# A change to a kernel

A Trainium2 kernel in raw Bass. Each change is traced through the code before it is run; then its result is given, and at the end why.

## The inputs

The reference program's inputs, by name, type and shape:

~~~text
L0_attn_x: float32 [2, 1024, 128]
L0_attn_w_qkv: float32 [384, 128]
L0_attn_w_out: float32 [128, 128]
L0_ffn_gate_W: float32 [128, 8]
L0_ffn_gate_b: float32 [8]
L0_ffn_W1: float32 [8, 128, 256]
L0_ffn_b1: float32 [8, 256]
L0_ffn_W2: float32 [8, 256, 128]
L0_ffn_b2: float32 [8, 128]
L0_ffn_ln_gamma: float32 [128]
L0_ffn_ln_beta: float32 [128]
~~~

## The kernel

This version passes the check below. Parts that the changes do not touch are left out, as marked.

~~~python
import concourse.bass as bass
from concourse import mybir
from contextlib import ExitStack
def preln_block_kernel(nc, x, wqkvT, woT, gateW, gateb, W1, W2, bias, gamma, beta,
                       ident, identb, kconst, qconst, maxsel, prefmask, prefmaskT,
                       headsel, selgrp, upper, onesb, upto, steps, out):
    fp32 = mybir.dt.float32
    bf16 = mybir.dt.bfloat16
    i32 = mybir.dt.int32
    ALU = mybir.AluOpType
    ACT = mybir.ActivationFunctionType
    AX = mybir.AxisListType
    D = 128
    NH, HD = 16, 8
    SEQ = 1024
    W, PRE = 64, 16
    ST = 512
    NS = 4
    NT = ST // 128
    NC = ST // W
    NB = NS // 2
    BT = SEQ // 128
    E, HID = 8, 256
    NBLK = BT + E - 1
    CH = 5
    NCH = NBLK // CH
    NPROD = 6
    ROWS = NPROD * HD
    MROW = ROWS + 1
    NU = NT * 5
    EPS = 1e-5
    SCALE = float(HD) ** -0.5
    XM = 64
    QPUT = [(0, 0, 3, 1), (1, 3, 5, 1), (2, 5, 6, 1)]
    KPUT = [(0, 1, 6, 2), (1, 2, 5, 2), (2, 0, 1, 1)]
    qd = nc.dram_tensor("qstack", [NS, NH, HD, NPROD, ST], bf16).ap()
    kd = nc.dram_tensor("kstack", [NB, NH, HD, NPROD, SEQ], bf16).ap()
    xs = [nc.dram_tensor(f"slots_in{b}", [NBLK * 128, D], fp32).ap() for b in range(NB)]
    ys = [nc.dram_tensor(f"slots_out{i}", [NBLK * 128, D], fp32).ap() for i in range(2 * NB)]
    ctx = ExitStack()
    with ctx:
        def sb(name, shape, dt=fp32):
            return ctx.enter_context(nc.sbuf_tensor(name, shape, dt))
        def sem(name):
            return ctx.enter_context(nc.semaphore(name))
        wqkv_s = sb("wqkv_s", [128, 3 * D])
        wo_s = sb("wo_s", [128, D])
        gw_s = sb("gw_s", [128, E])
# ... lines 49 to 81 left out
        bst = scr[:, :, :].rearrange("p a t -> p (a t)").rearrange("p (t d) -> p t d", d=D)
        xnT = sb("xnT", [128, 2, XM + ST])
        kf = sb("kf", [128, ST])
        qf = sb("qf", [128, 2, ST])
        parts = sb("parts", [128, 2, 3, ST], bf16)
        kp = parts[:, 0]
# ... lines 88 to 90 left out
        xg = sb("xg", [128, 8, PRE])
        kg = sb("kg", [128, 2, NH, PRE])
        vg = sb("vg", [128, 2, 4, 4, 32])
        vaug = sb("vaug", [128, 2, 2, NT, NH, HD + 1])
        QS = sb("QS", [128, 2, NH, ST], bf16)
        KS = sb("KS", [128, 2, NH, NC, 2 * W], bf16)
# ... lines 97 to 102 left out
        PG = pgx[:, 0:2 * ST].rearrange("p (g t) -> p g t", g=2)
        xns = [a.rearrange("p (t d) -> p t d", t=NT) for a in (PG[:, 0, :], PG[:, 1, :], qr, qr)]
        xin = pgx[:, :].rearrange("p (a j d) -> p a j d", a=2, j=CH)
        PT = sb("PT", [128, 2, NH, W])
# ... lines 107 to 109 left out
        qc_s = early[:, 4 * ST:5 * ST]
        oS = sb("oS", [128, 2, 4, 256])
        rden = sb("rden", [128, 2, NH])
        otok = sb("otok", [128, 2, NH, HD])
        oT = sb("oT", [128, 2, D])
        xn2 = sb("xn2", [128, NS, NT, D])
# ... lines 116 to 140 left out
        eb = sb("eb", [128, NB, 2, 16], i32)
        xT = oS[:, 0, 0, :].rearrange("p (a m) -> p a m", a=2)
        hs = oS[:, 0, 1:3, :]
        hT = oS[:, 1, 0:2, :]
        yb = ptf[:, 0:2 * CH * D].rearrange("p (a j d) -> p a j d", a=2, j=CH)
        pb = [ctx.enter_context(nc.psum_tensor(f"bank{i}", [128, 512], fp32)) for i in range(2)]
        ring = ctx.enter_context(nc.psum_tensor("ring", [128, 4, 512], fp32))
        pa = [ctx.enter_context(nc.psum_tensor(f"aux{i}", [128, 512], fp32)) for i in range(2)]
# ... lines 149 to 156 left out
        ORDER = ["L0", "L1", "A0", "A1", "L2", "C0", "D0", "A2", "E0", "L3", "D1", "A3", "E1", "D2", "E2",
                 "D3", "E3", "G1", "R0", "M0", "M1", "N0", "N1"]
        GATHERS = ["M0", "M1", "N0", "N1"]
        def run(**stages):
            for st in ORDER:
                if st[0] in stages:
                    stages[st[0]](int(st[1]))
# ... lines 164 to 180 left out
        def stage_before(st):
            i = ORDER.index(st) - 1
            while ORDER[i][0] in "LMN":
                i -= 1
            return ORDER[i]
        def done(kind, st):
            return sum(q[0] == kind for q in ORDER[:ORDER.index(st)])
        def rows_stored(eng, i):
            end = NCH * (i + 1)
            eng.wait_ge(s["ys_wr0"], 16 * ((end + 1) // 2))
            eng.wait_ge(s["ys_wr1"], 16 * (end // 2))
        def aux_bank(n, u):
            return [pa[0], pa[1], ring[:, 0], ring[:, 1], ring[:, 2], ring[:, 3]][u % 6] if n == 0 else pa[u % 2]
        def y_bank(i):
            return pb[0] if i < SHARE else pb[i % 2]
        def gate_bank(n):
            return pa[1] if n < NS - 1 else pb[1]
        def count_bank(b):
            bank = pa[0] if b == 0 else pb[1]
            return bank[:, 0:BT * 2 * E], bank[:, BT * 2 * E:(BT + 1) * 2 * E]
        def units_at(n, c):
            first = 0 if n == 0 else 1
            return range(NU * max(c - first, 0) // (NC - first), NU * max(c + 1 - first, 0) // (NC - first))
        ALL = NBLK * 2 * NB
        GATE_STEP, EX_STEP, COUNT_STEP = 1, 6, 5
        LENT = 10
        SHARE = 5
        def token_copy(eng, copy, i):
            eng.wait_ge(s["xT_ps"], i + 1)
            if i >= 2:
                eng.wait_ge(s["hm_ps"], i - 1)
            copy(xT[:, i % 2, :], pa[i % 2][:, 0:128]).then_inc(s["xT_ok"], 1)
        def hidden_copy(eng, copy, i):
            eng.wait_ge(s["hT_ps"], i + 1)
            if i >= 2:
                eng.wait_ge(s["y_ps"], i - 1)
            copy(hT[:, i % 2, :], ring[:, 2 + i % 2, 0:HID]).then_inc(s["hT_ok"], 1)
        xv = x.rearrange("(s t p) d -> s p t d", t=NT, p=128)
        ov = out.rearrange("(s t p) d -> s p t d", t=NT, p=128)
        @block.sync
        def _(sp):
            sp.dma_start(x_s[:, 0], xv[0]).then_inc(s["x_in0"], 16)
            sp.dma_start(id_s[:, :], ident).then_inc(s["i_in"], 16)
            for dst, src in ((wqkv_s[:, :], wqkvT), (hsel_s[:, :], headsel), (gsel_s[:, :], selgrp),
                             (wo_s[:, :], woT), (bias_s[:, :], bias)):
                sp.dma_start(dst, src).then_inc(s["w_in"], 16)
            for n in range(1, NS):
                sp.dma_start(x_s[:, n], xv[n]).then_inc(s[f"x_in{n}"], 16)
            def stacks(n):
                slot, b, c0 = n % 2, n // 2, (n % 2) * ST
                sp.wait_ge(s["kparts"], n + 1)
                for p, j0, j1, dj in KPUT:
# ... lines 233 to 246 left out
                for c in range(NC):
                    if c == 2:
                        sp.wait_ge(s["qd_wr"], 48 * (n + 1))
                        if n < 2:
                            sp.wait_ge(s["st_init"], 2 * n + 2)
                        sp.dma_start(QS[0:ROWS, slot, :, :], qd[n].rearrange("h d j t -> (d j) h t"))\
                            .then_inc(s[f"qs_in{slot}"], 16)
                        sp.dma_start(QS[MROW:MROW + 2, slot, :, :],
                                     qconst[MROW:MROW + 2, None, :].broadcast_to((2, NH, ST))).then_inc(s[f"qs_in{slot}"], 16)
                    if c0 + c == 0:
                        src, dst = kv[:, :, 0:W], KS[0:ROWS, slot, :, c, W:2 * W]
                    else:
                        src, dst = kv[:, :, c0 + (c - 1) * W:c0 + (c + 1) * W], KS[0:ROWS, slot, :, c, :]
                    sp.dma_start(dst, src).then_inc(s[f"ks_in{slot}{c // 2}"], 16)
            def maxima(n):
                sp.wait_ge(s["mhl"], 2 * (n + 1))
                sp.dma_start(QS[MROW:MROW + 1, n % 2, :, :], mh[:, :]).then_inc(s["m_in"], 16)
                sp.dma_start(QS[MROW + 1:MROW + 2, n % 2, :, :], ml[:, :]).then_inc(s["m_in"], 16)
# ... lines 265 to 273 left out
            def slots_and_biases():
                sp.wait_ge(s["bp_ok"], 1)
                for p in range(3):
                    sp.dma_start(bpart[p:p + 1, :, :].rearrange("o a c -> o (a c)"), bp[:, p, :])\
                        .then_inc(s["bp_in"], 16)
                sp.wait_ge(s["zs_ok"], 1)
                for b in range(NB):
                    sp.dma_start(xs[b].rearrange("(j p) d -> p j d", p=128),
                                 zero_s[:, None, :].broadcast_to((128, NBLK, D))).then_inc(s["zs_wr"], 16)
            def late_loads():
                for dst, src in fs:
                    sp.dma_start(dst, src).then_inc(s["f_in"], 16)
            def D_(n):
                if n == 0:
                    sp.wait_ge(s["m_in"], 32)
                    late_loads()
                    slots_and_biases()
                if n + 1 < NS:
                    maxima(n + 1)
            def R_(_):
                for K in range(NCH * 2 * NB):
                    i, k = K // NCH, K % NCH
                    sp.wait_ge(s[f"xs_wr{i}"], 16 * BT)
                    if K < 2:
                        sp.wait_ge(s["pv_ok"], NC * NS)
                    else:
                        sp.wait_ge(s["xT_ps"], CH * (K - 1))
                    sp.dma_start(xin[:, K % 2], xs[i % NB].rearrange("(k j p) d -> k p j d", j=CH, p=128)[k])\
                        .then_inc(s[f"xin_in{K % 2}"], 16)
            def N_(b):
                for n in (2 * b, 2 * b + 1):
                    sp.wait_ge(s["outs_ok"], n + 1)
                    sp.dma_start(ov[n], xn2[:, n]).then_inc(s["out_wr"], 16)
# ... lines 307 to 309 left out
        def _(pool):
            count = [0]
            def link(ins):
                count[0] += 1
                ins.then_inc(s["pchain"], 1)
                pool.wait_ge(s["pchain"], count[0])
            nc.gpsimd.memset(half_s[:, :], -0.5).then_inc(s["vones"], 1)
            nc.gpsimd.memset(xnT[:, 0, 0:XM], 0.0).then_inc(s["vones"], 1)
            nc.gpsimd.memset(zero_row, 0.0).then_inc(s["zs_ok"], 1)
            pool.wait_ge(s["vones"], 2)
            def inv_std(var_ok, n, done, count=None, mv=mv, rstd=rstd):
                pool.wait_ge(s[var_ok], count or n + 1)
                link(nc.gpsimd.tensor_scalar(veps[:, :], mv[:, :, 1], EPS, None, ALU.add))
                nc.gpsimd.tensor_tensor(rstd[:, :], veps[:, :], half_s[:, :], ALU.pow).then_inc(s[done], 1)
            def L_(n):
                inv_std("stats", n, "rstd_ok")
                if n == 0:
                    nc.gpsimd.memset(vg[:], 0.0).then_inc(s["vones"], 1)
                    nc.gpsimd.memset(vaug[:], 1.0).then_inc(s["vones"], 1)
            def A_(n):
                pool.wait_ge(s["qh_ok"], n + 1)
                q = qf[:, n % 2, :]
                nc.gpsimd.tensor_tensor(qr, q, qp[:, 0, :], ALU.subtract).then_inc(s["qr_ok"], 1)
                pool.wait_ge(s["qm_ok"], n + 1)
                nc.gpsimd.tensor_tensor(qp[:, 2, :], qr, qp[:, 1, :], ALU.subtract)\
                    .then_inc(s["qparts"], 1)
            def E_(n):
                inv_std("stats2", n, "rstd2_ok")
                if n == 0:
                    pool.wait_ge(s["f_in"], 12 * 16)
                pool.wait_ge(s["xn2_ok"], NT * (n + 1))
                nc.gpsimd.tensor_tensor(x_s[:, n], x_s[:, n], bet_s[:, None, :].broadcast_to((128, NT, D)), ALU.add)\
                    .then_inc(s["xb_ok"], 1)
            def scatter(b, r, t, rows):
                nc.gpsimd.indirect_dma_start(
                    out=xs[b], out_offset=bass.IndirectOffsetOnAxis(ap=pos[:, b, t, r:r + 1], axis=0),
                    in_=rows, in_offset=None).then_inc(s[f"xs_wr{NB * r + b}"], 16)
            def G_(b):
                pool.wait_ge(s["pos_ok"], b + 1)
                pool.wait_ge(s["zs_wr"], 16 * NB)
                for t in range(BT):
                    scatter(b, 0, t, xn2[:, 2 * b + t // NT, t % NT, :])
# ... lines 352 to 364 left out
            def M_(b):
                gathers(f"M{b}", b, 0)
                for t in range(BT):
                    if t % NT == 0:
                        pool.wait_ge(s["bst_ok"], 2 * b + t // NT + 1)
                    scatter(b, 1, t, bst[:, t, :])
            def N_(b):
                gathers(f"N{b}", b, 1)
                for n in (2 * b, 2 * b + 1):
                    inv_std("stats3", n, "rstd3_ok", 2 * (n + 1), mv3[:, n % 2], rstd3[:, n % 2])
                    if b == 0:
                        finish(n)
            def finish(n):
                z = xn2[:, n]
                pool.wait_ge(s["rstd3_ok"], n + 1)
                pool.wait_ge(s["z_ok"], n + 1)
                link(nc.gpsimd.tensor_tensor(z, z, rstd3[:, n, :, None].broadcast_to((128, NT, D)), ALU.mult))
                nc.gpsimd.tensor_tensor(z, z, x_s[:, n], ALU.add).then_inc(s["outs_ok"], 1)
            def D_(n):
                if n == NS - 1:
                    G_(0)
            run(L=L_, A=A_, D=D_, E=E_, G=G_, M=M_, N=N_)
        @block.scalar
        def _(act):
# ... lines 389 to 392 left out
            def turned_tokens(n):
                slot = n % 2
                act.wait_ge(s["xnT_ps"], n + 1)
                if n == 0:
                    act.wait_ge(s["vones"], 2)
                if n >= 2:
                    act.wait_ge(s["v_ps"], 2 * (n - 1))
                if slot == 0:
                    if n >= 2:
                        act.wait_ge(s["v_ps"], 2 * n)
                        act.wait_ge(s["xg_ok"], n // 2)
                    nc.scalar.copy(xnT[:, 1, 0:XM], pa[1][:, ST - XM:ST]).then_inc(s["xnT_ok"], 1)
                nc.scalar.copy(xnT[:, slot, XM:XM + ST], pa[1][:, :]).then_inc(s["xnT_ok"], 1)
            def A_(n):
                slot = n % 2
                if n < 2:
                    turned_tokens(n)
                act.wait_ge(s["k_ps"], n + 1)
                if n >= 1:
                    act.wait_ge(s["kparts"], n)
                if done("E", f"A{n}"):
                    act.wait_ge(s["lg_ps"], done("E", f"A{n}"))
                nc.scalar.copy(kf[:, :], ring[:, 0, :]).then_inc(s["kf_ok"], 1)
                if n >= 1:
                    act.wait_ge(s["kd_wr"], 48 * n)
                nc.scalar.copy(kp[:, 0, :], ring[:, 0, :]).then_inc(s["kh_ok"], 1)
                act.wait_ge(s["q_ps"], n + 1)
                if n >= 2:
                    act.wait_ge(s["pg_ps"], 2 * (n - 1))
                    act.wait_ge(s["qparts"], n - 1)
                nc.scalar.mul(qf[:, slot, :], ring[:, 1, :], SCALE).then_inc(s["qf_ok"], 1)
                if n >= 1:
                    act.wait_ge(s["qd_wr"], 48 * n)
                nc.scalar.mul(qp[:, 0, :], ring[:, 1, :], SCALE).then_inc(s["qh_ok"], 1)
                if n == 0:
                    act.wait_ge(s["vones"], 4)
                if n >= 2:
                    act.wait_ge(s["pv_ok"], NC * (n - 1))
                for k in range(2):
                    act.wait_ge(s["v_ps"], 2 * n + k + 1)
                    nc.scalar.copy(vaug[:, slot, k, :, :, 0:HD],
                                   ring[:, 2 + k, :].rearrange("p (t h d) -> p t h d", t=NT, d=HD))\
                        .then_inc(s["v_ok"], 1)
                act.wait_ge(s["qr_ok"], n + 1)
                nc.scalar.copy(qp[:, 1, :], qr).then_inc(s["qm_ok"], 1)
            def D_(n):
                for g in range(2):
                    act.wait_ge(s["pg_ps"], 2 * n + g + 1)
                    if n >= 1 and g == 0:
                        act.wait_ge(s["pv_ok"], NC * n)
                    nc.scalar.activation(PG[:, g, :], pa[g][:, :], ACT.Exp).then_inc(s["pg_ok"], 1)
                for c in range(NC):
                    i = NC * n + c
                    act.wait_ge(s["s2_ps"], i + 1)
                    if i >= 2:
                        act.wait_ge(s["pv_ok"], i - 1)
                    nc.scalar.activation(PT[:, i % 2].rearrange("p (g h) q -> p g (h q)", g=2),
                                         ring[:, 2 * (i % 2):2 * (i % 2) + 2, :], ACT.Exp)\
                        .then_inc(s["pt_ok"], 1)
                    if c == 1 and n >= 1:
                        gate_operand(n - 1)
                    if c % 4 == 0 and c > 0:
                        output(n, c // 4 - 1)
                    if n == NS - 1 and c == 1:
                        G_(0)
                if n + 2 < NS:
                    turned_tokens(n + 2)
                output(n, 1)
            def output(n, hf):
                act.wait_ge(s["pv_ok"], NC * n + 4 * (hf + 1))
                if n >= 1 and hf == 0:
                    act.wait_ge(s["oT_ps"], NT * n)
                nc.scalar.copy(oS[:, hf, 0:2], pb[0][:, :].rearrange("p (g q) -> p g q", g=2))\
                    .then_inc(s["oS_ok"], 1)
            def E_(n):
                for t in range(NT):
                    i = NT * n + t
                    act.wait_ge(s["o2_ps"], i + 1)
                    if i >= 2:
                        act.wait_ge(s["att_ps"], i - 1)
                    nc.scalar.copy(oT[:, i % 2, :], ring[:, t, 0:D]).then_inc(s["oT_ok"], 1)
            def gate_operand(n):
                act.wait_ge(s["xn2T_ps"], n + 1)
                if n >= 1:
                    act.wait_ge(s["lg_ps"], n)
                act.wait_ge(s["kparts"], min(n + 3, NS))
                nc.scalar.copy(xn2T[:, :], gate_bank(n)[:, :]).then_inc(s["xn2T_ok"], 1)
            def G_(b):
                act.wait_ge(s["dif_ok"], b + 1)
                nc.scalar.activation(ex[:, :, :], dif[:, :, :], ACT.Exp).then_inc(s["ex_ok"], 1)
            def R_(_):
                for st in range(ALL + 3):
                    if st == GATE_STEP + 1:
                        gate_operand(3)
                    if st == EX_STEP:
                        G_(1)
                    i = st - 3
                    if i >= 0:
                        K = i // CH
                        act.wait_ge(s["y_ps"], i + 1)
                        if K >= 2 and i % CH == 0:
                            act.wait_ge(s[f"ys_wr{K % 2}"], 16 * (K // 2))
                        nc.scalar.copy(yb[:, K % 2, i % CH, :], y_bank(i)[:, 0:D]).then_inc(s["yb_ok"], 1)
                        if i % CH == CH - 1:
                            act.wait_ge(s["yb_ok"], CH * (K + 1))
                            act.dma_start(ys[K // NCH].rearrange("(k j p) d -> k p j d", j=CH, p=128)[K % NCH],
                                          yb[:, K % 2]).then_inc(s[f"ys_wr{K % 2}"], 16)
                    i = st - 2
                    if 0 <= i < LENT:
                        hidden_copy(act, nc.scalar.copy, i)
                    i = st - 1
                    if 0 <= i < ALL:
                        act.wait_ge(s["hm_ps"], i + 1)
                        if i >= 2:
                            act.wait_ge(s["hT_ps"], i - 1)
                        nc.scalar.activation(hs[:, i % 2, :], ring[:, i % 2, 0:HID], ACT.Relu)\
                            .then_inc(s["hs_ok"], 1)
                    if st < LENT:
                        token_copy(act, nc.scalar.copy, st)
            run(A=A_, D=D_, E=E_, R=R_)
        @block.tensor
        def _(pe):
            mm = nc.tensor.matmul
            def turn_tokens(n):
                pe.wait_ge(s["xn_ok"], NT * (n + 1))
                for t in range(NT):
                    last = nc.tensor.transpose(pa[1][:, t * 128:(t + 1) * 128], xns[n][:, t, :], id_s[:, :])
                last.then_inc(s["xnT_ps"], 1)
            def A_(n):
                slot = n % 2
                if n == 0:
                    pe.wait_ge(s["i_in"], 16)
                if n == 1:
                    pe.wait_ge(s["xnT_ok"], 2)
                if n < 2:
                    turn_tokens(n)
                if n >= 1:
                    psum_read(pe, stage_before(f"A{n}"), ring_only=True)
                pe.wait_ge(s["xnT_ok"], n + 1 + n // 2 + 1)
                if n == 0:
                    pe.wait_ge(s["w_in"], 5 * 16)
                xt = xnT[:, slot, XM:XM + ST]
                mm(ring[:, 0, :], wqkv_s[:, D:2 * D], xt, start=True, stop=True).then_inc(s["k_ps"], 1)
                mm(ring[:, 1, :], wqkv_s[:, 0:D], xt, start=True, stop=True).then_inc(s["q_ps"], 1)
                for k in range(2):
                    for t in range(NT):
                        c = t * 128 + (XM if k == 0 else 0)
                        last = mm(ring[:, 2 + k, t * 128:(t + 1) * 128], xnT[:, slot, c:c + 128],
                                  wqkv_s[:, 2 * D:3 * D], start=True, stop=True)
                    last.then_inc(s["v_ps"], 1)
                if slot == 0:
                    pe.wait_ge(s["xg_ok"], n // 2 + 1)
                    pe.wait_ge(s["kh_ok"], n + 1)
                    mm(ring[:, 0, 0:D], xg[:, :, :].rearrange("p a k -> p (a k)"), wqkv_s[:, 2 * D:3 * D],
                       start=True, stop=True).then_inc(s["vg_ps"], 1)
            def unit(n, u):
                slot, b, t, g = n % 2, n // 2, u // 5, u % 5
                i = NU * n + u
                banks = 6 if n == 0 else 2
                if u >= banks or n >= 1:
                    pe.wait_ge(s["max_ok"], i + 1 - banks)
                dst = aux_bank(n, u)
                if g == 0:
                    pe.wait_ge(s[f"ks_in{slot}{t}"], 32 * (b + 1))
                if g < 4:
                    for hh in range(4):
                        for p in range(2):
                            c, h = 2 * t + p, 4 * g + hh
                            last = mm(dst[W * p:W * (p + 1), hh * 128:(hh + 1) * 128],
                                      QS[:, slot, h, c * W:(c + 1) * W], KS[:, slot, h, c, :],
                                      start=(hh == 0), stop=True, skip_group_check=True)
                else:
                    first = slot == 0 and t == 0
                    last = mm(dst[:, 0:NH * PRE], qf[:, slot, t * 128:(t + 1) * 128],
                              kg[:, b].rearrange("p h k -> p (h k)"), start=True, stop=not first)
                    if first:
                        last = mm(dst[:, 0:NH * PRE], idb_s[:, :], pm_s[:, :], start=False, stop=True)
                last.then_inc(s["s1_ps"], 1)
            def operands(n):
                if n == 0:
                    pe.wait_ge(s["c_in"], 96)
                pe.wait_ge(s[f"qs_in{n % 2}"], 32 * (n // 2 + 1))
                pe.wait_ge(s["kg_ok"], n // 2 + 1)
            def turn_maxima(n):
                pe.wait_ge(s["mt_ok"], n + 1)
                for t in range(NT):
                    last = nc.tensor.transpose(pa[0][0:NH, t * 128:(t + 1) * 128], mt[:, t, :], id_s[:, :])
                last.then_inc(s["mT_ps"], 1)
            def C_(n):
                psum_read(pe, stage_before(f"C{n}"))
                operands(n)
                for u in range(NU):
                    unit(n, u)
                turn_maxima(n)
            def D_(n):
                slot, b = n % 2, n // 2
                psum_read(pe, stage_before(f"D{n}"))
                pe.wait_ge(s["mhl"], 2 * (n + 1))
                pe.wait_ge(s["vg_ok"], 2 * (b + 1))
                pe.wait_ge(s["v_ok"], 2 * (n + 1))
                for g in range(2):
                    mm(pa[g][:, :], kg[:, b, 8 * g:8 * g + 8].rearrange("p h k -> p (h k)"), qf[:, slot, :],
                       start=True, stop=False)
                    mm(pa[g][:, :], msel_s[:, g, :], mh[:, :], start=False, stop=False)
                    if slot == 0:
                        mm(pa[g][:, 0:PRE], pmT_s[:, :], idb_s[:, 0:PRE], start=False, stop=False)
                    mm(pa[g][:, :], msel_s[:, g, :], ml[:, :], start=False, stop=True).then_inc(s["pg_ps"], 1)
                pe.wait_ge(s["m_in"], 32 * (n + 1))
                def scores(c):
                    i = NC * n + c
                    if i >= 2:
                        pe.wait_ge(s["pt_ok"], i - 1)
                    for h in range(NH):
                        last = mm(ring[:, 2 * (i % 2) + h // 8, (h % 8) * W:(h % 8 + 1) * W],
                                  KS[:, slot, h, c, :], QS[:, slot, h, c * W:(c + 1) * W],
                                  start=(h % 8 == 0), stop=True, skip_group_check=True)
                    last.then_inc(s["s2_ps"], 1)
                def values(c):
                    i = NC * n + c
                    pe.wait_ge(s["pt_ok"], i + 1)
                    if c % 4 == 0:
                        if i >= 4:
                            pe.wait_ge(s["oS_ok"], i // 2)
                        for g in range(4):
                            mm(pb[g // 2][:, (g % 2) * 256:(g % 2 + 1) * 256],
                               vg[:, b, g].rearrange("p i e -> p (i e)"),
                               PG[:, g // 2, (c // 4) * 256:(c // 4 + 1) * 256],
                               start=(g % 2 == 0), stop=True, skip_group_check=True)
                    for h in range(NH):
                        g, q = h // 4, h % 4
                        col = (g % 2) * 256 + (c % 4) * W
                        last = mm(pb[g // 2][32 * q:32 * q + HD + 1, col:col + W],
                                  vaug[:, slot, 0 if c % 2 else 1, c // 2, h, :], PT[:, i % 2, h, :],
                                  start=False, stop=True, skip_group_check=True)
                    last.then_inc(s["pv_ok"], 1)
                scores(0)
                pe.wait_ge(s["pg_ok"], 2 * (n + 1))
                for c in range(NC):
                    if c + 1 < NC:
                        scores(c + 1)
                    if n >= 1 and c == 1:
                        gate_logits(n - 1)
                        values(c)
                        pe.wait_ge(s["lg_ok"], n)
                    if n + 1 < NS:
                        if c == (0 if n == 0 else 1):
                            operands(n + 1)
                        todo = list(units_at(n, c))
                        for u in todo[:2]:
                            unit(n + 1, u)
                    if n == 0 or c != 1:
                        values(c)
                    if n + 1 < NS:
                        for u in todo[2:]:
                            unit(n + 1, u)
                    if n >= 1 and c == 0:
                        if n == NS - 1:
                            G_(0)
                        turn_gate_operand(n - 1)
                if n + 2 < NS:
                    pe.wait_ge(s["max_ok"], NU * (n + 2))
                    turn_tokens(n + 2)
                if n + 1 < NS:
                    turn_maxima(n + 1)
            def E_(n):
                pe.wait_ge(s["oS_ok"], 4 * (n + 1))
                pe.wait_ge(s["pt_ok"], NC * (n + 1))
                after = stage_before(f"E{n}")
                if after[0] == "A":
                    m = int(after[1])
                    pe.wait_ge(s["xnT_ok"], m + 1 + m // 2 + 1)
                for t in range(NT):
                    i = NT * n + t
                    if t >= 2:
                        pe.wait_ge(s["otok_ok"], i - 1)
                    if t == 1:
                        if n + 1 < NS:
                            pe.wait_ge(s["mhl"], 2 * (n + 2))
                        else:
                            pe.wait_ge(s["pos_ok"], 1)
                    for g in range(4):
                        last = nc.tensor.transpose(pa[1 - t % 2][:, g * 128:(g + 1) * 128],
                                                   oS[:, t // 2, g, (t % 2) * 128:(t % 2 + 1) * 128], id_s[:, :])
                    last.then_inc(s["oT_ps"], 1)
                    if t == 1 and after[0] == "A":
                        psum_read(pe, after)
                    if t >= 1:
                        back(i - 1)
                    if t >= 2:
                        project(i - 2)
                back(NT * n + 3)
                project(NT * n + 2)
                project(NT * n + 3)
            def turn_gate_operand(n):
                for t in range(NT):
                    pe.wait_ge(s["xn2_ok"], NT * n + t + 1)
                    last = nc.tensor.transpose(gate_bank(n)[:, t * 128:(t + 1) * 128], xn2[:, n, t, :], id_s[:, :])
                last.then_inc(s["xn2T_ps"], 1)
            def gate_logits(n):
                pe.wait_ge(s["xn2T_ok"], n + 1)
                if n == 0:
                    pe.wait_ge(s["f_in"], 12 * 16)
                for t in range(NT):
                    last = mm(gate_bank(n)[:, t * E:(t + 1) * E], xn2T[:, t * 128:(t + 1) * 128], gw_s[:, :],
                              start=True, stop=True)
                last.then_inc(s["lg_ps"], 1)
            def back(i):
                pe.wait_ge(s["otok_ok"], i + 1)
                nc.tensor.transpose(ring[:, i % 4, 0:D], otok[:, i % 2].rearrange("p h d -> p (h d)"), id_s[:, :])\
                    .then_inc(s["o2_ps"], 1)
            def project(i):
                pe.wait_ge(s["oT_ok"], i + 1)
                mm(ring[:, i % 4, D:2 * D], oT[:, i % 2, :], wo_s[:, :], start=True, stop=True)\
                    .then_inc(s["att_ps"], 1)
            def G_(b):
                pe.wait_ge(s["oh_ok"], b + 1)
                def row(t):
                    return ohb[:, t].rearrange("p r e -> p (r e)")
                C = 2 * E
                before, total = count_bank(b)
                mm(before, up_s[:, :], ohb[:, :, :, :].rearrange("p t r e -> p (t r e)"),
                   start=True, stop=True, skip_group_check=True)
                for t in range(BT - 1):
                    mm(before[:, (t + 1) * C:BT * C].rearrange("p (t c) -> p t c", c=C), ones_s[:, :],
                       row(t)[:, None, :].broadcast_to((128, BT - 1 - t, C)),
                       start=False, stop=True, skip_group_check=True)
                for t in range(BT):
                    last = mm(total, ones_s[:, :], row(t), start=False, stop=True, skip_group_check=True)
                last.then_inc(s["pos_ps"], 1)
            def experts_of(n):
                pe.wait_ge(s["eb_ok"], n % NB + 1)
                return nc.values_load_multi_w_load_instructions(
                    eb[0:1, n % NB, n // NB, 0:NBLK], engines=[mybir.EngineType.PE], min_val=0,
                    max_val=(E - 1) * 128,
                    skip_runtime_bounds_check_because="the kernel clips the expert to the last one")[1]
            def R_(_):
# ... lines 729 to 731 left out
                for st in range(ALL + 3):
                    if st % NBLK == 0 and 0 < st < ALL:
                        off.update({st + k: o for k, o in enumerate(experts_of(st // NBLK))})
                    if 0 <= st - 3:
# ... lines 736 to 741 left out
                        for a in range(2):
                            mm(y_bank(i)[:, 0:D], hT[:, i % 2, a * 128:(a + 1) * 128],
                               w2_s[:, a, bass.ds(o, 128)], start=(a == 0), stop=False)
                        mm(y_bank(i)[:, 0:D], ones_s[0:3, :], bpart[0:3, 2, bass.ds(o, 128)],
                           start=False, stop=True).then_inc(s["y_ps"], 1)
                    if 0 <= st - 2 < ALL:
                        i = st - 2
# ... lines 749 to 751 left out
                        for a in range(2):
                            last = nc.tensor.transpose(ring[:, 2 + i % 2, a * 128:(a + 1) * 128],
                                                       hs[:, i % 2, a * 128:(a + 1) * 128], id_s[:, :])
                        last.then_inc(s["hT_ps"], 1)
                    if 0 <= st - 1 < ALL:
                        i, o = st - 1, off[st - 1]
                        pe.wait_ge(s["xT_ok"], i + 1)
                        if i >= 2:
                            pe.wait_ge(s["hs_ok"], i - 1)
                        dst = ring[:, i % 2, 0:HID].rearrange("p (a c) -> p a c", a=2)
                        mm(dst, xT[:, i % 2, :], w1_s[:, :, bass.ds(o, 128)], start=True, stop=False)
                        mm(dst, ones_s[0:3, :], bpart[0:3, 0:2, bass.ds(o, 128)], start=False, stop=True)\
                            .then_inc(s["hm_ps"], 1)
                    if st < ALL:
# ... lines 766 to 768 left out
                        if i >= 2:
                            pe.wait_ge(s["xT_ok"], i - 1)
                        nc.tensor.transpose(pa[i % 2][:, 0:128], xin[:, K % 2, st % CH, :], id_s[:, :])\
                            .then_inc(s["xT_ps"], 1)
                    if st == GATE_STEP:
# ... lines 774 to 780 left out
        def _(dve):
            v = nc.vector
            count = [0]
            def link(ins):
                count[0] += 1
                ins.then_inc(s["dchain"], 1)
                dve.wait_ge(s["dchain"], count[0])
            normed = []
            def stats(src, n, var_ok):
                for name, value in normed:
                    dve.wait_ge(s[name], value)
                for t in range(NT):
                    last = v.bn_stats(st6[:, t, :], src(t))
                link(last)
                for t in range(NT):
                    last = v.bn_aggr(mv[:, t, :], st6[:, t, :])
                last.then_inc(s[var_ok], 1)
            def L_(n):
                if n >= 2:
                    dve.wait_ge(s["xnT_ps"], n)
                    dve.wait_ge(s["qparts"], n)
                dve.wait_ge(s[f"x_in{n}"], 16)
                stats(lambda t: x_s[:, n, t, :], n, "stats")
                dve.wait_ge(s["rstd_ok"], n + 1)
                dve.wait_ge(s["stats"], n + 1)
                for t in range(NT):
                    v.tensor_scalar(xns[n][:, t, :], x_s[:, n, t, :], mv[:, t, 0:1], rstd[:, t:t + 1],
                                    ALU.subtract, ALU.mult).then_inc(s["xn_ok"], 1)
                normed[:] = [("xn_ok", NT * (n + 1))]
            def constant_rows(n):
                dve.wait_ge(s["c_in"], 96)
                v.tensor_copy(KS[:, n].rearrange("p h c k -> p h (c k)"),
                              kc_s[:, None, n, :].broadcast_to((128, NH, 2 * ST))).then_inc(s["st_init"], 1)
                v.tensor_copy(QS[:, n, :, :], qc_s[:, None, :].broadcast_to((128, NH, ST))).then_inc(s["st_init"], 1)
            def A_(n):
                if n == 1:
                    constant_rows(n)
                if n % 2 == 0:
                    dve.wait_ge(s["xnT_ok"], n + 1 + n // 2 + 1)
                    if n >= 2:
                        dve.wait_ge(s["vg_ps"], n // 2)
                    v.tensor_copy(xg[:, :, :], xnT[:, 0, None, XM:XM + PRE].broadcast_to((128, 8, PRE)))\
                        .then_inc(s["xg_ok"], 1)
                dve.wait_ge(s["kf_ok"], n + 1)
                if n % 2 == 0:
                    if n == 0:
                        dve.wait_ge(s["w_in"], 5 * 16)
                    v.tensor_tensor(kg[:, n // 2], kf[:, None, 0:PRE].broadcast_to((128, NH, PRE)),
                                    hsel_s[:, :, None].broadcast_to((128, NH, PRE)), ALU.mult)\
                        .then_inc(s["kg_ok"], 1)
                dve.wait_ge(s["kh_ok"], n + 1)
                link(v.tensor_tensor(kr, kf[:, :], kp[:, 0, :], ALU.subtract))
                link(v.tensor_copy(kp[:, 1, :], kr))
                v.tensor_tensor(kp[:, 2, :], kr, kp[:, 1, :], ALU.subtract).then_inc(s["kparts"], 1)
                if n % 2 == 0:
                    b = n // 2
                    dve.wait_ge(s["vg_ps"], b + 1)
                    dve.wait_ge(s["vones"], 4)
                    v.tensor_tensor(vg[:, b, :, :, 0:HD].rearrange("p g i d -> p (g i) d"),
                                    ring[:, 0, 0:D].rearrange("p (h d) -> p h d", d=HD),
                                    gsel_s[:, :, None].broadcast_to((128, NH, HD)), ALU.mult)\
                        .then_inc(s["vg_ok"], 1)
                    v.tensor_copy(vg[:, b, :, :, HD].rearrange("p g i -> p (g i)"), gsel_s[:, :])\
                        .then_inc(s["vg_ok"], 1)
                if n == 0:
                    constant_rows(n)
                if n == 1:
                    link(v.tensor_copy(bp[:, 0, :], bias_s[:, :]))
                    link(v.tensor_tensor(br[:, :], bias_s[:, :], bp[:, 0, :], ALU.subtract))
                    link(v.tensor_copy(bp[:, 1, :], br[:, :]))
                    v.tensor_tensor(bp[:, 2, :], br[:, :], bp[:, 1, :], ALU.subtract).then_inc(s["bp_ok"], 1)
            def unit_max(n, u):
                t, g = u // 5, u % 5
                i = NU * n + u
                dve.wait_ge(s["s1_ps"], i + 1)
                if g < 4:
                    v.tensor_reduce(m4[:, t, 4 * g:4 * g + 4], aux_bank(n, u)[:, :].rearrange("p (h k) -> p h k", h=4),
                                    AX.X, ALU.max).then_inc(s["max_ok"], 1)
                else:
                    v.tensor_reduce(mg[:, t, :], aux_bank(n, u)[:, 0:NH * PRE].rearrange("p (h k) -> p h k", h=NH),
                                    AX.X, ALU.max).then_inc(s["max_ok"], 1)
            def maxima(n):
                dve.wait_ge(s["max_ok"], NU * (n + 1))
                v.tensor_tensor(mt[:, :, :], m4[:, :, :], mg[:, :, :], ALU.max).then_inc(s["mt_ok"], 1)
                dve.wait_ge(s["mT_ps"], n + 1)
                if n >= 1:
                    dve.wait_ge(s["m_in"], 32 * n)
                    dve.wait_ge(s["pg_ps"], 2 * n)
                v.tensor_copy(mh[:, :], pa[0][0:NH, :]).then_inc(s["mhl"], 1)
                dve.wait_ge(s["mhl"], 2 * n + 1)
                v.tensor_tensor(ml[:, :], pa[0][0:NH, :], mh[:, :], ALU.subtract).then_inc(s["mhl"], 1)
            def C_(n):
                for u in range(NU):
                    unit_max(n, u)
                maxima(n)
            def D_(n):
                if n >= 1:
                    dve.wait_ge(s["mt_ok"], n)
                if n == NS - 1:
                    select(0, 0)
                    select(0, 1)
                for c in range(NC):
                    if n >= 1 and c == 1:
                        if n == NS - 1:
                            place(0, 0)
                        logits(n - 1)
                        if n == NS - 1:
                            place(0, 1)
                    if n + 1 < NS:
                        for u in units_at(n, c):
                            unit_max(n + 1, u)
                    if c % 4 == 3:
                        hf = c // 4
                        dve.wait_ge(s["pv_ok"], NC * n + 4 * (hf + 1))
                        if n >= 1:
                            dve.wait_ge(s["oT_ps"], NT * n)
                        v.tensor_copy(oS[:, hf, 2:4], pb[1][:, :].rearrange("p (g q) -> p g q", g=2))\
                            .then_inc(s["oS_ok"], 1)
                if n + 1 < NS:
                    maxima(n + 1)
            def E_(n):
                for t in range(NT):
                    i = NT * n + t
                    dve.wait_ge(s["oT_ps"], i + 1)
                    o = pa[1 - t % 2][:, :].rearrange("p (h e) -> p h e", e=32)
                    if i >= 2:
                        dve.wait_ge(s["otok_ok"], i - 1)
                        dve.wait_ge(s["o2_ps"], i - 1)
                    link(v.reciprocal(rden[:, i % 2, :], o[:, :, HD]))
                    v.tensor_tensor(otok[:, i % 2], o[:, :, 0:HD], rden[:, i % 2, :, None].broadcast_to((128, NH, HD)),
                                    ALU.mult).then_inc(s["otok_ok"], 1)
                for name, value in normed:
                    dve.wait_ge(s[name], value)
                for t in range(NT):
                    i = NT * n + t
                    dve.wait_ge(s["att_ps"], i + 1)
                    v.tensor_tensor(x_s[:, n, t, :], ring[:, t, D:2 * D], x_s[:, n, t, :], ALU.add)\
                        .then_inc(s["x1_ok"], 1)
                    dve.wait_ge(s["x1_ok"], i + 1)
                    link(v.bn_stats(st6[:, t, :], x_s[:, n, t, :]))
                    last = v.bn_aggr(mv[:, t, :], st6[:, t, :])
                last.then_inc(s["stats2"], 1)
                if n < NS - 1:
                    second_norm(n)
            def second_norm(n):
                dve.wait_ge(s["rstd2_ok"], n + 1)
                dve.wait_ge(s["stats2"], n + 1)
                for t in range(NT):
                    v.tensor_scalar(xn2[:, n, t, :], x_s[:, n, t, :], mv[:, t, 0:1], rstd[:, t:t + 1],
                                    ALU.subtract, ALU.mult).then_inc(s["xn2_ok"], 1)
                normed[:] = [("xn2_ok", NT * (n + 1))]
            def logits(n):
                if n == 0:
                    dve.wait_ge(s["f_in"], 12 * 16)
                dve.wait_ge(s["lg_ps"], n + 1)
                v.tensor_tensor(lg[:, n // 2, (n % 2) * NT:(n % 2 + 1) * NT, :],
                                gate_bank(n)[:, 0:NT * E].rearrange("p (t e) -> p t e", t=NT),
                                gb_s[:, None, :].broadcast_to((128, NT, E)), ALU.add).then_inc(s["lg_ok"], 1)
            def bc(a):
                return a[:, :, None].broadcast_to((128, BT, E))
            def select(b, r):
                dve.wait_ge(s["lg_ok"], 2 * (b + 1))
                io = steps_s[:, None, 0:E].broadcast_to((128, BT, E))
                cur = lg2[:, :, :] if r else lg[:, b]
                link(v.tensor_reduce(top[:, r, :], cur, AX.X, ALU.max))
                link(v.tensor_tensor(tmp8[:, :, :], cur, bc(top[:, r, :]), ALU.is_lt))
                link(v.scalar_tensor_tensor(tmp8[:, :, :], tmp8[:, :, :], 16.0, io, ALU.mult, ALU.add))
                link(v.tensor_reduce(pk[:, :, r], tmp8[:, :, :], AX.X, ALU.min))
                link(v.tensor_tensor(oh[:, :, r, :], bc(pk[:, :, r]), io, ALU.is_equal))
                if r == 0:
                    link(v.scalar_tensor_tensor(lg2[:, :, :], oh[:, :, 0, :], -3.0e38, lg[:, b],
                                                ALU.mult, ALU.add))
                    return
                v.tensor_copy(ohb[:, :, :, :], oh[:, :, :, :]).then_inc(s["oh_ok"], 1)
                v.tensor_tensor(dif[:, :, 0:E], lg[:, b], bc(top[:, 0, :]), ALU.subtract)
                v.tensor_tensor(dif[:, :, E], top[:, 1, :], top[:, 0, :], ALU.subtract).then_inc(s["dif_ok"], 1)
            def place(b, part):
                if part == 1:
                    return blocks_and_values(b)
                before, total = count_bank(b)
                dve.wait_ge(s["pos_ps"], b + 1)
                link(v.tensor_copy(cnt[:, :], total))
                link(v.scalar_tensor_tensor(cmp_, steps_s[:, None, 0:BT].broadcast_to((128, 2 * E, BT)), 128.0,
                                            cnt[:, :, None].broadcast_to((128, 2 * E, BT)), ALU.mult, ALU.is_lt))
                link(v.tensor_reduce(nblk[:, :, :].rearrange("p r e -> p (r e)"), cmp_, AX.X, ALU.add))
                for r in range(2):
# ... lines 967 to 1017 left out
            def rows_in(q, hf):
                dve.wait_ge(s["yga_in" if hf == 0 else "ygb_in"], 16 * NT * (q + 1))
            def weigh(b, r, hf, pair):
                for t in range(2 * pair, 2 * pair + 2):
                    k = hf * NT + t
                    last = v.scalar_tensor_tensor(xn2[:, 2 * b + hf, t, :], yg[:, k, :], val[:, b, k, r:r + 1],
                                                  xn2[:, 2 * b + hf, t, :], ALU.mult, ALU.add)
                return last
            def boost(b, hf):
                rows_in(GATHERS.index(f"M{b}"), hf)
                if b == 1:
                    dve.wait_ge(s["xs_wr2"], 16 * BT)
                v.scalar_tensor_tensor(bst[:, hf * NT:(hf + 1) * NT, :], yg[:, hf * NT:(hf + 1) * NT, :], 0.5,
                                       xn2[:, 2 * b + hf], ALU.mult, ALU.add).then_inc(s["bst_ok"], 1)
            def weigh_first(b, k):
                dve.wait_ge(s["bst_ok"], 2 * b + k // 2 + 1)
                weigh(b, 0, k // 2, k % 2).then_inc(s["yg_used"], 1)
            def weigh_second(b, hf, k):
                q = GATHERS.index(f"N{b}")
                if k == 0:
                    rows_in(q, hf)
                    dve.wait_ge(s["yg_used"], 4 * q + 2 * hf)
                weigh(b, 1, hf, k).then_inc(s["yg_used"], 1)
            def second_stats(b, hf, k):
                n = 2 * b + hf
                dve.wait_ge(s["yg_used"], 4 * GATHERS.index(f"N{b}") + 2 * hf + 2)
                if b == 1:
                    dve.wait_ge(s["outs_ok"], hf + 1)
                for t in (2 * k, 2 * k + 1):
                    last = v.bn_stats(st6[:, t, :], xn2[:, n, t, :])
                link(last)
                for t in (2 * k, 2 * k + 1):
                    last = v.bn_aggr(mv3[:, hf, t, :], st6[:, t, :])
                last.then_inc(s["stats3"], 1)
            def centre(n):
                z = xn2[:, n]
                dve.wait_ge(s["stats3"], 2 * (n + 1))
                for t in range(NT):
                    last = v.scalar_tensor_tensor(z[:, t, :], z[:, t, :], mv3[:, n % 2, t, 0:1], gam_s[:, :],
                                                  ALU.subtract, ALU.mult)
                last.then_inc(s["z_ok"], 1)
            def result(n):
                z = xn2[:, n]
                dve.wait_ge(s["z_ok"], n + 1)
                dve.wait_ge(s["rstd3_ok"], n + 1)
                dve.wait_ge(s["xb_ok"], n + 1)
                for t in range(NT):
                    last = v.scalar_tensor_tensor(z[:, t, :], z[:, t, :], rstd3[:, n % 2, t:t + 1], x_s[:, n, t, :],
                                                  ALU.mult, ALU.add)
                last.then_inc(s["outs_ok"], 1)
            def N_(b):
                if b == 1:
                    for hf in range(2):
                        for k in range(2):
                            weigh_second(1, hf, k)
                        for k in range(2):
                            second_stats(1, hf, k)
                        centre(2 + hf)
                        result(2 + hf)
            run(L=L_, A=A_, C=C_, D=D_, E=E_, R=R_, N=N_)
_WEIGHTS = ["L0_attn_x", "L0_attn_w_qkv", "L0_attn_w_out", "L0_ffn_gate_W", "L0_ffn_gate_b", "L0_ffn_W1",
            "L0_ffn_b1", "L0_ffn_W2", "L0_ffn_b2", "L0_ffn_ln_gamma", "L0_ffn_ln_beta"]
def _constants(np, bf16):
    D, NH, HD, W, PRE, ST, E = 128, 16, 8, 64, 16, 512, 8
    BIG = -(2.0 ** 100)
    col = np.arange(ST) % W
    row = np.arange(W)[:, None]
    kconst = np.zeros((128, 2, 8, 2, W), np.float32)
# ... lines 1086 to 1093 left out
    qconst[48] = 1.0
    qconst[W:] = (col[None, :] == row)
    maxsel = np.zeros((NH, 2, 128), np.float32)
    for h in range(NH):
        maxsel[h, h // 8, (h % 8) * PRE:(h % 8 + 1) * PRE] = -1.0
    q, k = np.arange(128)[:, None], np.arange(PRE)[None, :]
    after = np.where(k > q, BIG, 0.0).astype(np.float32)
    prefmask = np.tile(after, (1, NH))
    prefmaskT = np.tile(np.where(q < PRE, after, 0.0), (1, 8))
    p = np.arange(128)
    headsel = (p[:, None] // HD == np.arange(NH)[None, :]).astype(np.float32)
    selgrp = (p[:, None] // PRE == np.arange(NH)[None, :] % 8).astype(np.float32)
    upper = (p[:, None] < p[None, :]).astype(np.float32)
# ... lines 1107 to 1113 left out
def kernel(**inputs):
# ... lines 1115 to 1129 left out
    args = [nc.dram_tensor("in_" + n, v.shape, mybir.dt.from_np(v.dtype), kind="ExternalInput").ap()
            for n, v in arrays.items()]
    out = nc.dram_tensor("out_0", (2048, 128), mybir.dt.float32, kind="ExternalOutput").ap()
# ... lines 1133 to 1136 left out
~~~

## The check

Each version is built for the chip and then run in the instruction-level simulator with its race detector on. The run must end, and the outputs must be finite and agree with the reference within bounds. A version can fail by a data race, a semaphore race, a deadlock, NaN or inf, wrong values, a read of memory that it has not written, or a refusal by the build. The simulator fills memory that was never written with NaN and refuses most reads of bytes that still belong to an earlier tile. The race detector takes semaphore waits and drains, with what follows from them, as order. Queue order serves between TensorE's matmuls and transposes, except in the row-tile case below; on another engine it does not order a compute instruction's write after an earlier compute instruction's read, whatever the distance. It also counts as data races, when nothing orders them, two engines on one PSUM bank and 32-partition quadrant, reads included; two matmuls from different row tiles of one tiling mode into one bank and quadrant; and two Pool instructions in which different Q7 cores both read or both write the same 16 partitions, the cores being counted from each operand's start partition. A wait on an engine's compute instruction covers its earlier compute instructions. Most reads of SBUF or PSUM bytes last written under another tensor's name are refused, padding included.

## Change 1, to the kernel above

~~~diff
--- before.py
+++ after.py
@@ -591,7 +591,8 @@
                 pe.wait_ge(s["vg_ok"], 2 * (b + 1))
                 pe.wait_ge(s["v_ok"], 2 * (n + 1))
                 for g in range(2):
-                    mm(pa[g][:, :], kg[:, b, 8 * g:8 * g + 8].rearrange("p h k -> p (h k)"), qf[:, slot, :],
+                    rows = slice(64 * g, 64 * (g + 1))
+                    mm(pa[g][:, :], kg[rows, b, 8 * g:8 * g + 8].rearrange("p h k -> p (h k)"), qf[rows, slot, :],
                        start=True, stop=False)
                     mm(pa[g][:, :], msel_s[:, g, :], mh[:, :], start=False, stop=False)
                     if slot == 0:
@@ -614,9 +615,10 @@
                         if i >= 4:
                             pe.wait_ge(s["oS_ok"], i // 2)
                         for g in range(4):
+                            rows = slice(64 * (g % 2), 64 * (g % 2 + 1))
                             mm(pb[g // 2][:, (g % 2) * 256:(g % 2 + 1) * 256],
-                               vg[:, b, g].rearrange("p i e -> p (i e)"),
-                               PG[:, g // 2, (c // 4) * 256:(c // 4 + 1) * 256],
+                               vg[rows, b, g].rearrange("p i e -> p (i e)"),
+                               PG[rows, g // 2, (c // 4) * 256:(c // 4 + 1) * 256],
                                start=(g % 2 == 0), stop=True, skip_group_check=True)
                     for h in range(NH):
                         g, q = h // 4, h % 4
~~~

### Trace

1. Hunks.
- Hunk 1, TensorE `D_`, prefix scores: the first matmul into `pa[g]` contracts over `rows = slice(64*g, 64*(g+1))` of `kg` and `qf` instead of 128 partitions. Banks `pa[0]`, `pa[1]`; semaphore `pg_ps` unchanged.
- Hunk 2, `values(c)`, `c % 4 == 0`: four matmuls into `pb[g // 2]` contract over `rows = slice(64*(g%2), ...)` of `vg` and `PG`. Banks `pb[0]`, `pb[1]`; no semaphore added or removed.

2. Hunk 1, values. Are the dropped rows zero? `kg[:, b]` is `kf * hsel_s`, with `headsel = p // HD == h`. Head h is non-zero on partitions 8h..8h+7. For g=0, heads 0..7 occupy partitions 0..63; for g=1, heads 8..15 occupy 64..127. Both match `rows`, so the sum is unchanged.

3. Hunk 2, values. `vg[:, b, :, :, 0:HD]` viewed as `(g i)` = head h is multiplied by `gsel_s`, with `selgrp = p // PRE == h % 8`. Head h is non-zero on partitions 16(h%8)..+15.
- g=0: heads 0..3, partitions 0..63, `rows` 0:64.
- g=1: heads 4..7, 64..127, `rows` 64:128.
- g=2: heads 8..11, 0..63. g=3: heads 12..15, 64..127.
Column `HD` holds `gsel_s`, the same support; columns 9..31 hold the memset 0. Only zeros are dropped.

4. Legality. Both operands of each matmul start at the same partition, 0 or 64, with K=64. The Trainium skill, "TensorE: Matmul & The Clock Gate", states that the row tile follows the operands' start partition, with 0/32/64/96 allowed. Shapes: `kg` [64,128] with `qf` [64,512] into 512 columns; `vg` [64,128] with `PG` [64,256]. The reads are subsets of the former reads of the same names, so writers and waits (`vg_ok`, `pg_ok`) still cover them.

5. Hunk 1, banks. g=0: row tile 0, 64 rows by 128 columns, into `pa[0]`. g=1: row tile 64 into `pa[1]`. The banks differ. What follows in `pa[1]`: the `msel_s`/`mh` matmuls (`maxsel` has NH=16 rows; the allocation of `msel_s` is left out) and, for slot 0, `pmT_s` with `idb_s`. If K=16 these use a smaller row tile, another tiling mode than 64 rows, and the check counts only different row tiles of one mode. Whether the detector orders matmuls across modes is not shown; this stays a possible fault only.

6. Hunk 2, banks by hand, n=0, c=0, i=0.
- g=0: `pb[0][:, 0:256]`, rows 0:64, `start=True`.
- g=1: `pb[0][:, 256:512]`, rows 64:128, `start=False`.
- g=2: `pb[1][:, 0:256]`, rows 0:64, `start=True`.
- g=3: `pb[1][:, 256:512]`, rows 64:128, `start=False`.
Each output spans 128 partitions (`(i e)` = 4×32 columns of the stationary operand), so all four quadrants. g=0 and g=1 have the same shape, K=64, M=128, hence one tiling mode, with row tiles 0 and 64, in one bank.

7. Does anything order g=0 before g=1? The waits `pt_ok >= i+1` and, for i>=4, `oS_ok >= i//2` stand before the `for g` loop. Inside the loop there is no wait, no `then_inc` and no drain; the only increment is `last.then_inc(s["pv_ok"], 1)` after the head loop. Queue order remains, and the check excludes it across row tiles. The Trainium skill, "PSUM — Partial Sum Buffer", says different row tiles may not access one bank at the same time, that software must synchronise them, and that a different address in the same bank and quadrant still collides. Disjoint columns 0:256 and 256:512 therefore give no protection. The pair g=0/g=1 conflicts on `pb[0]`, and g=2/g=3 on `pb[1]`.

8. Other trips. c=4, i=4: waits `oS_ok >= 2`, columns 256:512 of `PG`, the same output banks and the same pair. Last: n=3, c=4, i=28, `oS_ok >= 14`, the same again. The conflict occurs twice per n, eight times in all.

9. Remaining places. Written bits: g=0 with `start=True` clears the bank's bits on all quadrants and g=1 overwrites where they are clear; in order, the result equals the former one. The following `vaug` matmuls use K=128 with 9 output partitions, a different mode. Semaphore counts are untouched, so no new deadlock or semaphore race arises. `psum_read`, `stacks` and parts of `_constants` are left out and do not bear on steps 6–7.

10. Weighing. The arithmetic and operands hold (steps 2–4). The bank conflict of step 7 is certain on every schedule, first at `values(0)` of D0 on `pb[0]`. The possible cross-mode fault of step 5 would come slightly earlier and be of the same kind. The version is expected to fail as a data race, a PSUM bank conflict between row tiles.

Verdict before the run: it fails with a data race (chance of passing: 6 in 100).

### Result

The version failed with a data race.

~~~text
PsumBankConflict: PSUM bank conflict (core 0): PE WRITE(bank0) and the earlier PE WRITE(bank0) both use PSUM bank 0, partitions 0-31, and nothing orders them: the earlier instruction is PE instruction #223 and engine PE is only synchronized with PE instructions through #190. PSUM collision: two Tensor Engine matmuls from different row tiles (stationary operands at SBUF partitions 0 and 64, tiling mode 64x128) write the same PSUM bank quadrant (partitions 0-127 and 0-127) without ordering. The PE array runs different row tiles of one tiling mode concurrently; on trn2 this is NRT error 1004 (PSUM_COLLISION) at 4 or more fp32 columns per matmul and silently wrong sums at 1-2 columns.
Prior Instruction I-1476 :  PE Matmult wait:S[pt_ok]>=1 out=[dt.float32@bank0_set:[[512, 128], [1, 256]]] in=[dt.float32@pgx_set:[[1280, 64], [1, 256]], dt.float32@vg_set:[[1024, 64], [1, 128]]] start_tensor_calc=True stop_tensor_calc=True tile_size=(64, 128) tile_position=(0, 0) 
Current Instruction I-1477 :  PE Matmult out=[dt.float32@bank0_set+256:[[512, 128], [1, 256]]] in=[dt.float32@pgx_set+81920:[[1280, 64], [1, 256]], dt.float32@vg_set+65664:[[1024, 64], [1, 128]]] start_tensor_calc=False stop_tensor_calc=True tile_size=(64, 128) tile_position=(64, 0) 
~~~

## Trying a fix

Step 7 found it: I-1476 and I-1477 are its g=0 and g=1, positions (0, 0) and (64, 0) of mode 64x128, both writing bank0. Each bank must take one row tile: `g % 2` picks `rows`, so it must also pick `pb`; `oS` readers follow that order.

~~~diff
--- before.py
+++ after.py
@@ -617,12 +617,12 @@
                         for g in range(4):
                             rows = slice(64 * (g % 2), 64 * (g % 2 + 1))
-                            mm(pb[g // 2][:, (g % 2) * 256:(g % 2 + 1) * 256],
+                            mm(pb[g % 2][:, (g // 2) * 256:(g // 2 + 1) * 256],
                                vg[rows, b, g].rearrange("p i e -> p (i e)"),
                                PG[rows, g // 2, (c // 4) * 256:(c // 4 + 1) * 256],
-                               start=(g % 2 == 0), stop=True, skip_group_check=True)
+                               start=(g // 2 == 0), stop=True, skip_group_check=True)
                     for h in range(NH):
                         g, q = h // 4, h % 4
-                        col = (g % 2) * 256 + (c % 4) * W
-                        last = mm(pb[g // 2][32 * q:32 * q + HD + 1, col:col + W],
+                        col = (g // 2) * 256 + (c % 4) * W
+                        last = mm(pb[g % 2][32 * q:32 * q + HD + 1, col:col + W],
                                   vaug[:, slot, 0 if c % 2 else 1, c // 2, h, :], PT[:, i % 2, h, :],
                                   start=False, stop=True, skip_group_check=True)
@@ -675,5 +675,6 @@
                     for g in range(4):
                         last = nc.tensor.transpose(pa[1 - t % 2][:, g * 128:(g + 1) * 128],
-                                                   oS[:, t // 2, g, (t % 2) * 128:(t % 2 + 1) * 128], id_s[:, :])
+                                                   oS[:, t // 2, 2 * (g % 2) + g // 2,
+                                                      (t % 2) * 128:(t % 2 + 1) * 128], id_s[:, :])
                     last.then_inc(s["oT_ps"], 1)
                     if t == 1 and after[0] == "A":
~~~

Groups 0 and 2 use row tile 0 in `pb[0]`; groups 1 and 3 use row tile 64 in `pb[1]`. Groups 0 and 1 clear their banks first. The unchanged copies put groups 0, 2, 1, 3 into `oS`, which the transposes undo. Semaphore counts and space stay the same. The remaining risk is a left-out reader of `oS`, or a conflict with the K=128 `vaug` matmuls in another mode; both look unlikely. Chance of passing: 90 in 100.

The patched version passed the check.

The pass confirms the regrouping: values still agree, and the checker reports no row-tile conflict. It was not run on a chip. The patch cures the fault, adds no wait, and keeps both hunks; no other printed place needs mending. "Each bank must take one row tile" is too strong: the K=128 `vaug` matmuls also write these banks, and a wait between the two row tiles would serve too.

## Why change 1 failed

The rule comes from the message and from the Trainium skill, "PSUM — Partial Sum Buffer", which agree: different row tiles of one tiling mode may not write one bank and quadrant unordered. Before the change these matmuls contracted over 128 partitions, one row tile, so queue order served.

The same page reports error 1004 on trn2 at 4 or more fp32 columns per matmul; these write 256, so error 1004 is to be expected on a chip (not run).

The trace in hindsight. Step 7 decided it, on the bank and row-tile table of step 6. The g=2/g=3 pair on `pb[1]` is not reported, and the patch removes it too.

Step 5's cross-mode doubt did not come true in the check: the patched version keeps the narrowed `pa[g]` matmuls with the `msel_s` matmuls behind them, and passes. The allocation of `msel_s` is left out, but `v.tensor_copy(mh[:, :], pa[0][0:NH, :])` gives `mh` NH=16 rows, so the `msel_s` matmuls contract over 16 partitions, as step 5 supposed. The patched version also keeps the `rows` slices of `kg`, `qf`, `vg` and `PG` and agrees with the reference, which bears out steps 2 to 4 in the simulator.

To carry over. When a change narrows a matmul's contraction to a slice of partitions, list each matmul's row tile, tiling mode, bank and quadrants. Two row tiles of one mode need separate banks, separate quadrants, or a wait or an explicit drain between them, since disjoint columns do not protect them.
